# A change to a kernel

A Trainium2 kernel in raw Bass. Each change is traced through the code before it is run; then its result is given, and at the end why.

## The inputs

From the reference program:

~~~python
kernel_name = 'mk_flamingo_gated_d1_seqx_r4_ca9f71'
~~~

The reference program's inputs, by name, type and shape:

~~~text
x: float32 [4, 512, 256]
ctx_512: float32 [4, 1601, 128]
g_xattn: float32 [1]
g_ffn: float32 [1]
L0_xattn_Wk: float32 [256, 256]
L0_xattn_bk: float32 [256]
L0_xattn_Wq: float32 [256, 256]
L0_xattn_bq: float32 [256]
L0_xattn_Wv: float32 [256, 256]
L0_xattn_bv: float32 [256]
L0_xattn_Wck: float32 [128, 256]
L0_xattn_bck: float32 [256]
L0_xattn_Wcq: float32 [256, 256]
L0_xattn_bcq: float32 [256]
L0_xattn_Wcv: float32 [128, 256]
L0_xattn_bcv: float32 [256]
L0_xattn_Wp: float32 [256, 256]
L0_xattn_bp: float32 [256]
L0_ffn_sg: float32 [704, 256]
L0_ffn_su: float32 [704, 256]
L0_ffn_sd: float32 [256, 704]
L0_ffn_rg: float32 [7, 704, 256]
L0_ffn_ru: float32 [7, 704, 256]
L0_ffn_rd: float32 [7, 256, 704]
L0_ffn_wr: float32 [7, 256]
L0_ffn_rb: float32 [7]
~~~

## The kernel

This version passes the check below. Parts that the changes do not touch are left out, as marked.

~~~python
from contextlib import ExitStack
import numpy as np
import concourse.bass as bass
from concourse import mybir
F32 = mybir.dt.float32
BF16 = mybir.dt.bfloat16
U32 = mybir.dt.uint32
ACT = mybir.ActivationFunctionType
ALU = mybir.AluOpType
AX_X = mybir.AxisListType.X
P = 128
B, T, C = 4, 512, 256
TC, CC = 1601, 128
H, D = 16, 16
NB = 4
NU = B * H
TT = T // P
NT = B * TT
CT = -(-TC // P)
CTAIL = TC - (CT - 1) * P
VT = TT + CT
NE, I = 7, 704
TOP = 2
E8 = NE + 1
CH = I // 2
CUTS = [(c * CH + i, min(P, CH - i)) for c in range(2) for i in range(0, CH, P)]
IT = len(CUTS)
WHOLE, REST = divmod(I, P)
SHARED_CUTS = [(i, min(P, I - i)) for i in range(0, I, P)]
assert len(SHARED_CUTS) == IT == WHOLE + 1 and 2 * REST == P
WE = 4 * I + IT * C
NTOK = B * T
NSLOT = (NTOK * TOP + NE * (P - 1)) // P
SHARED = NE
ROUTE_WIDTHS = [P, P, P, NT, E8 * E8, NSLOT, NSLOT + 1, NT, 1]
ROUTE_COLS = sum(ROUTE_WIDTHS)
ROUTE_AT = [(sum(ROUTE_WIDTHS[:i]), sum(ROUTE_WIDTHS[:i + 1])) for i in range(len(ROUTE_WIDTHS))]
SCALE = float(D) ** -0.5
EPS = 1e-5
LOW = -1e30
KROWS = 6 * D
MROWS = 2
VW = 32
CHUNK = 512
NCH = TC // CHUNK
TAIL = TC - NCH * CHUNK
MAX_PIECES = [("cross", qt, j) for qt in range(TT) for j in range(NCH)] + [("tail",), ("pair",), ("self", 2), ("self", 3)]
NMAX = len(MAX_PIECES)
X, Y = True, False
GROUPS = [[(X, 0, 0), (X, 1, 512)], [(X, 2, 0), (Y, 0, 512)], [(Y, 1, 0), (Y, 3, 384), (Y, 2, 512)],
          [(X, 3, 0), (X, 4, 512)], [(X, 5, 0), (X, 6, 512)], [(X, 7, 0), (X, 8, 512)],
          [(X, 9, 0), (X, 10, 512)], [(X, 11, 0), (X, 12, 512)]]
BUFFER = [0, 1, 2, 3, 4, 1, 5, 3]
BUF_AT = [0, 1024, 2048, 2816, 3840, 4864]
BUF_END = 5888
NG = len(GROUPS)
BATCHES = [[(X, 0), (X, 1), (X, 2), (Y, 0)], [(X, 3), (X, 4), (X, 5), (Y, 1)],
           [(X, 6), (X, 7), (X, 8), (Y, 2)], [(X, 9), (X, 10), (X, 11), (X, 12)]]
AFTER = [1, 4, 5, 7]
NPV = 2 * len(BATCHES)
def half_batch(i):
    batch, half = divmod(i, 2)
    out = []
    for cross, kt in BATCHES[batch]:
        first = 0 if cross else kt * P
        out.append((cross, kt, max(first, half * T // 2), (half + 1) * T // 2, first))
    if i == 2:
        out.append((Y, TT - 1, (TT - 1) * P, T, (TT - 1) * P))
    return [t for t in out if t[2] < t[3]]
FREED = [-6, -2, -2, 0, -2, 2, 0, 4]
WHERE = {(c, kt): BUF_AT[BUFFER[g]] + c0 for g, grp in enumerate(GROUPS) for c, kt, c0 in grp}
NR = 3
CPAD = CT * P
HALF = NMAX // 2
MAXED = NMAX + HALF
LN_SUMS_AT, LN_STD_AT, LN_ROWS_AT = 12, 8, 4
def schedule():
    out = []
    for g in range(NG):
        tiles = [("score", g, i) for i in range(len(GROUPS[g]))]
        out += tiles[:1] + [("max", 2 * g)] + tiles[1:] + [("values", g - 3)]
        if g == 4:
            out.append(("norm",))
        if g == 6:
            out.append(("rows",))
        out.append(("max", 2 * g + 1))
    return out
XN_BANK = [0, 1, 4, 5, 6, 4, 5, 6]
SCALE_LAG = 5
REST_AT = 6
OUTPUTS_AT = 11
def run_steps(eng, step):
    step(0, 0, False, True, True)
    step(1, 1, True, True, True)
    turns = (NU - 2 - 2) // NR
    with eng.Fori(0, turns) as i:
        for r in range(NR):
            step(i * NR + (r + 2), (r + 2) % NR, True, True, True)
    for u in range(NR * turns + 2, NU):
        step(u, u % NR, True, u + 1 < NU, u + 2 < NU)
TURN_AT = [16, 10, 10, 10]
PREP_CHUNKS = [(0, 401), (401, 801), (801, 1201), (1201, 1601)]
def width(cross, kt):
    return T if cross else T - kt * P
PE_ORDER = schedule()
def program(nc, a):
    ctx = ExitStack()
    with ctx:
        def sb(name, shape, dt=F32):
            return ctx.enter_context(nc.sbuf_tensor(name, shape, dt))
        def sem(name):
            return ctx.enter_context(nc.semaphore(name))
        q_parts = nc.dram_tensor("q_parts", (NU, D, 3, 2 * T), BF16, kind="Internal").ap()
        k_parts = nc.dram_tensor("k_parts", (NU, D, 3, T + TC), BF16, kind="Internal").ap()
        xn_rows = nc.dram_tensor("xn_rows", (NTOK, C), F32, kind="Internal").ap()
        ps = ctx.enter_context(nc.psum_tensor("ps", [P, 7, 512], F32))
        ps7 = ctx.enter_context(nc.psum_tensor("ps7", [P, 512], F32))
        x = sb("x", [P, NT, C])
        xnT = sb("xnT", [P, 2, B * T])
        shared = sb("shared", [P, NT * C])
        xn = shared[:, :].rearrange("p (t c) -> p t c", t=NT)
        parts = [("values", NU * VT * D), ("big", B * TC), ("kst", NR * (T + CPAD) // 2), ("qst", NR * T),
                 ("vst", NR * VT * VW), ("wq", 6 * C), ("wck", C), ("wv", 2 * C), ("wcv", C), ("res", NB * 512)]
        place, end = {}, 0
        for part, n in parts:
            place[part] = (end, end + n)
            end += n
        arena = sb("arena", [P, max(end, (NE + 1) * WE)])
        def region(part):
            return arena[:, place[part][0]:place[part][1]]
        v_all = region("values").rearrange("p (u t d) -> p u t d", u=NU, t=VT)
        big = region("big")
        ctxT = big
        identb = sb("identb", [P, P], BF16)
        maskq = sb("maskq", [P, 2 * P], BF16)
        maskk = sb("maskk", [P, P], BF16)
        ident = sb("ident", [P, P])
        masks = region("qst")[:, 0:3 * P]
        wq = region("wq").rearrange("p (w k c) -> p w k c", w=3, k=2)
        wck = region("wck")
        wv = region("wv").rearrange("p (k c) -> p k c", k=2)
        wcv = region("wcv")
        wp = sb("wp", [P, 2, C])
        bqk = sb("bqk", [P, 4, 2])
        bv = sb("bv", [P, 3, C])
        gates = sb("gates", [P, 2])
        tg = sb("tg", [P, 2])
        wr = sb("wr", [P, 2, NE])
        rb = sb("rb", [P, E8])
        desc = sb("desc", [P, E8])
        st = sb("st", [P, NT, 6])
        mv = sb("mv", [P, NT, 2])
        sd = sb("sd", [P, NT])
        rs = sb("rs", [P, NT])
        work = sb("work", [P, 3 * 1024])
        cut = work[:, :].bitcast(BF16).rearrange("p (b i t) -> p b i t", b=NB, i=3)
        res = region("res").rearrange("p (b t) -> p b t", b=NB)
        qst = region("qst").bitcast(BF16).rearrange("p (r i t) -> p r i t", r=NR, i=2)
        kst = region("kst").bitcast(BF16).rearrange("p (r t) -> p r t", r=NR)
        vst = region("vst").rearrange("p (r t w) -> p r t w", r=NR, t=VT)
        pr = big[:, 0:BUF_END]
        mx = sb("mx", [P, TT, NCH + 1])
        mneg = sb("mneg", [P, 2, TT])
        mparts = sb("mparts", [P, 2, TT, MROWS], BF16)
        osb = work[:, 2 * T:3 * T]
        sums = sb("sums", [P, 2, TT, D + 1])
        rsum = sb("rsum", [P, 2, TT])
        yb = sb("yb", [P, 2, TT, D])
        router = sb("router", [P, 4 * NT * E8])
        lg, key, s1, s2 = [router[:, NT * E8 * i:NT * E8 * (i + 1)].rearrange("p (t e) -> p t e", t=NT)
                        for i in range(4)]
        wr_cols = yb.rearrange("p a b d -> p (a b d)")[:, 0:2 * VW].rearrange("p (k w) -> p k w", k=2)
        logit_rows = wp[:, :, :].rearrange("p k c -> p (k c)")
        took = key
# ... lines 175 to 184 left out
        def rt(*shape):
            n = int(np.prod(shape))
            o = rt_end[0]
            rt_end[0] += n
            assert rt_end[0] <= NE * WE
            v = arena[:, o:o + n]
            if len(shape) == 2:
                v = v.rearrange("p (a b) -> p a b", a=shape[0])
            if len(shape) == 3:
                v = v.rearrange("p (a b c) -> p a b c", a=shape[0], b=shape[1])
            return v
        rconst = rt(ROUTE_COLS)
        before, ones, slot_of, bounds, below, tile_no, tile_begin, token_no, spare_row = [
            rconst[:, c0:c1] for c0, c1 in ROUTE_AT]
# ... lines 199 to 214 left out
        LEAD = NT // 2
# ... lines 216 to 232 left out
        names = ("loaded early late masks_load x_first seq1 seq2 seq3 setup_done ln_done std_ready sqrt_done prep_mm prep_freed hi_done mid_done "
                 "split_done scr0 scr1 scr2 scr3 stack0 stack1 stack2 v_ready qk_done exp_done pv_done max_mm max_red "
                 "m_all m_hi m_split rows_tr rows_ready o_evac rest_added norm_mm sums_in rsum_ready y_parts y_done  dve_chain "
                 "pool_chain y_turned y_freed proj_mm xn_turned xn_freed x2_ready tanh_done bias_gated x_biased wr_ready logits_mm logits_out logits_turned gap_ready exp2_done "
                 "first_rows rows_out took_ready counts_mm counts_out lane_ready table_mm table_out "
                 "shared_load routed_load route_load up_mm silu_done h_done down_mm acc_done gathered0 gathered1 turned xT_ready "
                 "up2_mm silu2_done h2_done h_turned hT_ready down2_mm y_ready scattered based routed").split()
        S = {n: sem(n) for n in names}
# ... lines 241 to 245 left out
        def sequences(b0, b1):
            return (x[:, b0 * TT:b1 * TT, :], a["x"][b0 * T:b1 * T].rearrange("(t p) c -> p t c", p=P))
# ... lines 248 to 271 left out
        LOAD_AFTER = [*range(5), *range(6, 6 + 2 * (len(later_loads) - 5), 2)]
        EARLY, LOADED, MASKS, LATE = [16 * len(l) for l in (early_loads, weight_loads, mask_loads, late_loads)]
        def mixed(some, others):
            return [p for _, p in sorted([((i + 0.5) / len(l), p) for l in (some, others) for i, p in enumerate(l)])]
# ... lines 276 to 290 left out
        NSPLIT = len(split_of)
        FIRST = NSPLIT // B
        begin = [min(n for n, p in enumerate(pieces) if p[0] != "max" and p[1] == b) for b in range(B)]
        SETUP = begin[1] + 4
        turn_end = {b: 1 + max(n for n, p in enumerate(pieces) if p[:2] == ("turn", b)) for b in range(B)}
        def scratch(b, t, hf, c0, c1):
            dst, at = ((q_parts, 0), (q_parts, T), (k_parts, 0), (k_parts, T))[t]
            u0 = b * H + hf * (H // 2)
            return dst[u0:u0 + H // 2, :, :, at + c0:at + c1].rearrange("u d i c -> (u d) i c")
        def place_of(t):
            return (0, 1, 2) if t < 2 else (2, 1, 0)
        @block.sync
        def _(sp):
# ... lines 304 to 309 left out
            RUNS = ((0, 48), (48, 80), (80, 96))
            def stack_load(u, r, run, q):
                d0, d1 = RUNS[run]
                n = (d1 - d0) // D
                if q:
                    dst = qst[d0:d1, r, :, :].rearrange("p i t -> p (i t)")
                    src = q_parts[bass.ds(u, 1), :, 0:n, :]
                else:
                    dst = kst[d0:d1, r, 0:T + TC]
                    src = k_parts[bass.ds(u, 1), :, 3 - n:3, :]
                sp.dma_start(dst, src.rearrange("a d i t -> (a i) d t")).then_inc(stack[r], 16)
            def stack_loads(u, r):
                for run in range(3):
                    stack_load(u, r, run, True)
                    stack_load(u, r, run, False)
# ... lines 325 to 371 left out
        def _(pe):
            def layer_turn(bank, b, k):
                for t in range(TT):
                    mm = pe.transpose(bank[:, t * P:(t + 1) * P], xn[:, b * TT + t, k * P:(k + 1) * P], ident[:, :])
                return mm
# ... lines 377 to 399 left out
            def max_piece(v, r, c):
                n = v * NMAX + (c - 1 - MAXED)
                if not (isinstance(n, int) and n <= 0):
                    pe.wait_ge(S["max_red"], n)
                max_product(v, r, c, ps[:, 4 + c % 2, :]).then_inc(S["max_mm"], 1)
            pe.wait_ge(S["early"], EARLY)
            for n, p in enumerate(pieces):
# ... lines 407 to 409 left out
                b = p[1]
                if b > 0 and n == begin[b]:
                    pe.wait_ge(sequence[b], 48)
                if p[0] == "max":
                    _, v, c = p
                    if v == 0 and c == 0:
                        pe.wait_ge(S["pool_chain"], 6)
                        pe.wait_ge(S["setup_done"], 1)
# ... lines 418 to 461 left out
            def values(u, r, i):
                pe.wait_ge(S["exp_done"], u * NG + (AFTER[i // 2] + 1))
                for cross, kt, a0, a1, first in half_batch(i):
                    rest = cross and kt == CT - 1
                    kn = CTAIL if rest else P
                    q = 3 if rest or not cross else kt % 3
                    sums_of = (ps7 if rest else ps[:, 6, :])[32 * q:32 * q + VW, a0:a1]
                    c0 = WHERE[cross, kt] + a0 - first
                    mm = pe.matmul(sums_of, vst[0:kn, r, TT + kt if cross else kt, :], pr[0:kn, c0:c0 + a1 - a0],
                                   start=(i == 0 or rest), stop=(i >= NPV - 2), skip_group_check=True)
                mm.then_inc(S["pv_done"], 1)
            def max_rows(v):
                pe.wait_ge(S["m_split"], v + 1)
                for i in range(2):
                    for t in range(TT):
                        r = 64 + 32 * i
                        mm = pe.matmul(ps7[r:r + MROWS, t * P:(t + 1) * P], mparts[:, i, t, :], identb[:, :],
                                       start=True, stop=True)
                mm.then_inc(S["rows_tr"], 1)
            def step(u, r, prev, nxt, nxt2):
                for item in PE_ORDER:
                    if item[0] == "score":
                        g = item[1]
                        if item[2] == 0:
                            if g == 0:
                                pe.wait_ge(S["rows_ready"], u * 2 + 2)
                            if prev or g >= 2:
                                pe.wait_ge(S["exp_done"], u * NG + (g - 1))
                        score(u, r, g, item[2])
                    elif item[0] == "values":
                        if item[1] < 0 and prev:
                            values(u - 1, (r - 1) % NR, NPV + item[1])
                        elif item[1] >= 0:
                            if item[1] == 0:
                                pe.wait_ge(S["v_ready"], u + 1)
                                if prev:
                                    pe.wait_ge(S["o_evac"], u)
                            values(u, r, item[1])
                    elif item[0] == "norm" and prev:
                        norm(u)
                    elif item[0] == "rows" and nxt:
                        if prev:
                            pe.wait_ge(S["sums_in"], u)
                        max_rows(u + 1)
                    elif item[0] == "max":
                        c = item[1]
                        if c < HALF and nxt:
                            max_piece(u + 1, (r + 1) % NR, c + HALF)
                        elif c >= HALF and nxt2:
                            if c == HALF:
                                r2 = (r + 2) % NR
                                pe.wait_ge(stack[r2], (u + 2 - r2) * 32 + 96)
                            max_piece(u + 2, (r + 2) % NR, c - HALF)
            def norm(u):
                pe.wait_ge(S["rest_added"], u)
                for t in range(TT):
                    mm = pe.transpose(ps7[:, t * P:(t + 1) * P], osb[:, t * P:(t + 1) * P], ident[:, :])
                mm.then_inc(S["norm_mm"], 1)
# ... lines 520 to 526 left out
            def logits():
                pe.wait_ge(S["wr_ready"], 1)
                pe.wait_ge(S["xn_freed"], 2 * B)
                for k in range(2):
                    for b in range(B):
                        mm = pe.matmul(ps7[VW * b:VW * (b + 1), :], wr_cols[:, k, :], xnT[:, k, b * T:(b + 1) * T],
                                       start=(k == 0), stop=(k == 1), skip_group_check=True)
                mm.then_inc(S["logits_mm"], 1)
            def turn_logits():
                pe.wait_ge(S["logits_out"], 1)
                for t in range(TT):
                    mm = pe.transpose(ps7[:, t * P:(t + 1) * P], logit_rows[:, t * P:(t + 1) * P], ident[:, :])
                mm.then_inc(S["logits_turned"], 1)
            pe.wait_ge(S["late"], LATE)
            pe.wait_ge(S["y_done"], NU)
            for n in range(8):
                b, k = divmod(n, 2)
# ... lines 544 to 546 left out
            def project(b):
                pe.wait_ge(S["y_freed"], 2 * b + 2)
                for t in range(b * TT, (b + 1) * TT):
                    bk = ps[:, 4 + t % 3, 0:C]
                    if t >= 3:
                        pe.wait_ge(S["x2_ready"], t - 2)
                    for k in range(2):
                        mm = pe.matmul(bk, xnT[:, k, t * P:(t + 1) * P], wp[:, k, :], start=(k == 0), stop=(k == 1))
                    mm.then_inc(S["proj_mm"], 1)
            def turn_xn(b):
                pe.wait_ge(S["ln_done"], NT + TT * (b + 1))
                if b == 0:
                    pe.wait_ge(S["y_freed"], 8)
                else:
                    pe.wait_ge(S["x2_ready"], NT)
                for k in range(2):
                    if XN_BANK.index(XN_BANK[2 * b + k]) < 2 * b + k:
                        pe.wait_ge(S["xn_freed"], 1 + XN_BANK.index(XN_BANK[2 * b + k]))
                    layer_turn(ps[:, XN_BANK[2 * b + k], :], b, k).then_inc(S["xn_turned"], 1)
            def shared_up(tb, it0=0, it1=IT):
                for it in range(it0, it1):
                    k0 = tb * IT + it
                    if k0 >= 2:
                        pe.wait_ge(S["h_done"], k0 - 1)
                    elif k0 == 0:
                        pe.wait_ge(S["xn_freed"], 2)
                    for j, w0 in enumerate((it * P, I + REST + it * P) if it < WHOLE else (it * P,)):
                        for k in range(2):
                            mm = pe.matmul(ps[:, 2 * (k0 % 2) + j, :], wgus[:, k, w0:w0 + P],
                                           xnT[:, k, tb * T:(tb + 1) * T], start=(k == 0), stop=(k == 1))
                    mm.then_inc(S["up_mm"], 1)
            def shared_down(tb):
                if tb:
                    pe.wait_ge(S["acc_done"], tb)
                pe.wait_ge(S["h_done"], (tb + 1) * IT)
                for t in range(TT):
                    out = ps[:, 4 + t // 2, (t % 2) * C:(t % 2 + 1) * C]
                    for it, (i0, m) in enumerate(SHARED_CUTS):
                        mm = pe.matmul(out, hT[tb % 2][0:m, it, t * P:(t + 1) * P], wds[0:m, it, :],
                                       start=(it == 0), stop=(it == IT - 1))
                mm.then_inc(S["down_mm"], 1)
            def count_tokens():
                pe.wait_ge(S["took_ready"], 1)
                flat = took.rearrange("p t e -> p (t e)")
                pe.matmul(ps[:, 6, 0:NT * E8], before, flat, start=True, stop=True)
                mm = pe.matmul(ps[:, 6, NT * E8:2 * NT * E8], ones, flat, start=True, stop=True)
                mm.then_inc(S["counts_mm"], 1)
            def fill_table(c):
                for n in range(4 * c, 4 * c + 4):
                    pe.wait_ge(S["lane_ready"], n + 1)
                    for j in range(4):
                        mm = pe.matmul(ps7[:, 0:2 * NSLOT], in_lane[:, n % 2, j, :], row_in[:, 4 * (n % 4) + j, :],
                                       start=(n + j == 0), stop=(n == 7 and j == 3), skip_group_check=True)
                    mm.then_inc(S["table_mm"], 1)
            def turn_rows(i, b, bank=5):
                pe.wait_ge(gathered[b], (i - b) * 8 + 16)
                for k in range(2):
                    mm = pe.transpose(ps[:, bank, k * P:(k + 1) * P], xg[:, b, k * P:(k + 1) * P], ident[:, :])
                mm.then_inc(S["turned"], 1)
            def up(i, b, e):
                pe.wait_ge(S["xT_ready"], i + 1)
                for c in range(2):
                    for j in range(2):
                        for k in range(2):
                            o = (2 * j + k) * I + c * CH
                            mm = pe.matmul(ps[:, 2 * c + j, 0:CH], xgT[:, b, k, :], weights[:, bass.ds(e, 1), o:o + CH],
                                           start=(k == 0), stop=(k == 1))
                    mm.then_inc(S["up2_mm"], 1)
            def down(i, e):
                pe.wait_ge(S["hT_ready"], i * 2 + 2)
                if not (isinstance(i, int) and i == 0):
                    pe.wait_ge(S["y_ready"], i)
                for it, (i0, m) in enumerate(CUTS):
                    o = 4 * I + it * C
                    mm = pe.matmul(ps[:, 4, 0:C], hidT[0:m, it, :], weights[0:m, bass.ds(e, 1), o:o + C],
                                   start=(it == 0), stop=(it == IT - 1))
                mm.then_inc(S["down2_mm"], 1)
            def turn_hidden(i):
                for c in range(2):
                    pe.wait_ge(S["h2_done"], i * 2 + (c + 1))
                    bank = ps[:, 6, :] if c == 0 else ps7
                    for n, (i0, m) in enumerate(CUTS[3 * c:3 * c + 3]):
                        mm = pe.transpose(bank[0:m, n * P:(n + 1) * P], hid[:, c, i0 - c * CH:i0 - c * CH + m], ident[:, :])
                    mm.then_inc(S["h_turned"], 1)
            def expert_of(i):
                return pe.value_load(tile_expert[0:1, bass.ds(i, 1)], min_val=0, max_val=NE - 1)
            def turn(i, b, last):
                up(i, b, expert_of(i))
                down(i - 1, expert_of(i - 1))
                if not last:
                    turn_rows(i + 1, 1 - b)
                turn_hidden(i)
# ... lines 639 to 672 left out
        def _(act):
            def deviations(k, b0, b1):
                act.wait_ge(S["std_ready"], k)
                act.activation(sd[:, b0 * TT:b1 * TT], sd[:, b0 * TT:b1 * TT], ACT.Sqrt).then_inc(S["sqrt_done"], 1)
            def first_part(n):
                _, b, t, hf, c0, c1 = pieces[n]
                s = split_of[n]
                act.wait_ge(S["prep_mm"], n + 1)
                if s >= NB:
                    act.wait_ge(scr[s % NB], 16 * (s // NB))
                act.activation(cut[:, s % NB, place_of(t)[0], 0:c1 - c0], ps[:, n % 7, 0:c1 - c0], ACT.Identity,
                               bias=bqk[:, t, hf:hf + 1]).then_inc(S["hi_done"], 1)
            def second_part(n):
                _, b, t, hf, c0, c1 = pieces[n]
                s = split_of[n]
                act.wait_ge(S["prep_freed"], n + 1)
                act.activation(cut[:, s % NB, place_of(t)[1], 0:c1 - c0], res[:, s % NB, 0:c1 - c0], ACT.Copy
                               ).then_inc(S["mid_done"], 1)
# ... lines 691 to 704 left out
            def rows(v, r):
                act.wait_ge(S["rows_tr"], v + 1)
                for i in range(2):
                    p0 = 64 + 32 * i
                    act.activation(qst[KROWS:KROWS + MROWS, r, i, :], ps7[p0:p0 + MROWS, :], ACT.Copy
                                   ).then_inc(S["rows_ready"], 1)
            def sums_out(u):
                act.wait_ge(S["pv_done"], u * NPV)
                act.activation(osb[:, :], ps[:, 6, :], ACT.Copy).then_inc(S["o_evac"], 1)
            def step(u, r, prev, nxt, nxt2):
                for g in range(NG):
                    act.wait_ge(S["qk_done"], u * NG + (g + 1))
                    if prev or FREED[g] > 0:
                        act.wait_ge(S["pv_done"], u * NPV + FREED[g])
                    n = sum(width(c, kt) for c, kt, _ in GROUPS[g])
                    c0 = BUF_AT[BUFFER[g]]
                    act.activation(pr[:, c0:c0 + n],
                                   ps[:, 2 * (g % 2):2 * (g % 2) + 2, :].rearrange("p b n -> p (b n)")[:, 0:n],
                                   ACT.Exp, scale=SCALE).then_inc(S["exp_done"], 1)
                    if g == 2 and prev:
                        sums_out(u)
                    if g == 6 and nxt:
                        rows(u + 1, (r + 1) % NR)
            rows(0, 0)
# ... lines 729 to 734 left out
                act.wait_ge(S["y_turned"], n + 1)
                act.activation(xnT[:, k, b * T:(b + 1) * T], ps[:, n % 4, :], ACT.Copy).then_inc(S["y_freed"], 1)
            def xn_out(b):
                for n in (2 * b, 2 * b + 1):
                    act.wait_ge(S["xn_turned"], n + 1)
                    act.activation(xnT[:, n % 2, b * T:(b + 1) * T], ps[:, XN_BANK[n], :], ACT.Copy).then_inc(S["xn_freed"], 1)
            def shared_silu(tb):
                for it, (i0, m) in enumerate(SHARED_CUTS):
                    k0 = tb * IT + it
                    act.wait_ge(S["up_mm"], k0 + 1)
                    if k0 >= 2:
                        act.wait_ge(S["h_done"], k0 - 1)
                    else:
                        act.wait_ge(S["first_rows"], 16)
                    act.activation(sg[0:m, k0 % 2, :], ps[0:m, 2 * (k0 % 2), :], ACT.Silu).then_inc(S["silu_done"], 1)
            deviations(1 + B, 0, 1)
            deviations(2 + B, 1, 2)
            xn_out(0)
            deviations(3 + B, 2, 3)
            deviations(4 + B, 3, 4)
            shared_silu(0)
            for b in range(1, B):
                xn_out(b)
            act.wait_ge(S["logits_mm"], 1)
            act.activation(logit_rows, ps7[:, :], ACT.Copy).then_inc(S["logits_out"], 1)
            shared_silu(1)
            act.wait_ge(S["gap_ready"], 1)
            act.activation(e2[:, :], e2[:, :], ACT.Exp).then_inc(S["exp2_done"], 1)
            act.wait_ge(S["counts_mm"], 1)
            act.activation(running[:, 0, LEAD:, :].rearrange("p t e -> p (t e)"), ps[:, 6, NT * E8:2 * NT * E8], ACT.Copy
                           ).then_inc(S["counts_out"], 1)
            shared_silu(2)
            shared_silu(3)
            act.wait_ge(S["table_mm"], 8)
            act.activation(table, ps7[:, 0:NSLOT], ACT.Copy)
            act.activation(slot_weight[:, :], ps7[:, NSLOT:2 * NSLOT], ACT.Copy).then_inc(S["table_out"], 1)
            def turn(i):
                for c in range(2):
                    act.wait_ge(S["up2_mm"], i * 2 + (c + 1))
                    act.activation(gate_s[:, c, :], ps[:, 2 * c, 0:CH], ACT.Silu).then_inc(S["silu2_done"], 1)
                for c in range(2):
                    act.wait_ge(S["h_turned"], i * 2 + (c + 1))
                    bank = ps[:, 6, :] if c == 0 else ps7
                    m = CUTS[2][1]
                    act.activation(hidT[:, 3 * c:3 * c + 2, :].rearrange("p i t -> p (i t)"), bank[:, 0:2 * P], ACT.Copy)
                    act.activation(hidT[0:m, 3 * c + 2, :], bank[0:m, 2 * P:3 * P], ACT.Copy).then_inc(S["hT_ready"], 1)
            turn(0)
            with act.Fori(1, NSLOT) as i:
                turn(i)
        @block.gpsimd
        def _(pool):
            pool.memset(v_all[:, :, VT - 1, :], 0.0).then_inc(S["pool_chain"], 1)
            pool.wait_ge(S["pool_chain"], 1)
            pool.memset(vst[:, :, :, D + 1:VW], 0.0).then_inc(S["pool_chain"], 1)
            pool.wait_ge(S["pool_chain"], 2)
            pool.memset(vst[:, :, :, D:D + 1], 1.0).then_inc(S["pool_chain"], 1)
            pool.wait_ge(S["pool_chain"], 3)
            pool.memset(kst[0:KROWS, :, T + TC:T + CPAD], 0.0).then_inc(S["pool_chain"], 1)
            pool.wait_ge(S["pool_chain"], 4)
            pool.memset(kst[KROWS:KROWS + MROWS, :, 0:T + TC], 1.0).then_inc(S["pool_chain"], 1)
            pool.wait_ge(S["pool_chain"], 5)
            pool.memset(kst[KROWS:KROWS + MROWS, :, T + TC:T + CPAD], 0.0).then_inc(S["pool_chain"], 1)
            pool.wait_ge(S["pool_chain"], 6)
            for n, p in enumerate(pieces):
                if p[0] != "split":
                    continue
                _, b, t, hf, c0, c1 = p
                s = split_of[n]
                w = c1 - c0
                if s:
                    pool.wait_ge(S["split_done"], s)
                pool.wait_ge(S["mid_done"], s + 1)
                pool.tensor_tensor(cut[:, s % NB, place_of(t)[2], 0:w], res[:, s % NB, 0:w],
                                   cut[:, s % NB, place_of(t)[1], 0:w], ALU.subtract).then_inc(S["split_done"], 1)
            def value_copy(v, r):
                src = v_all[:, bass.ds(v, 1), :, :]
                pool.tensor_copy(vst[:, r:r + 1, :, 0:D], src).then_inc(S["v_ready"], 1)
            def head_output(u):
                v = u - 1
                dst = xn[:, bass.ds(v // H * TT, TT), bass.ds(v % H * D, D)]
                pool.wait_ge(S["y_parts"], u)
                pool.tensor_tensor(dst, yb[:, 0, :, :], yb[:, 1, :, :], ALU.add).then_inc(S["y_done"], 1)
            def step(u, r, prev, nxt, nxt2):
                if nxt:
                    if prev:
                        pool.wait_ge(S["pv_done"], u * NPV)
                    value_copy(u + 1, (r + 1) % NR)
                    pool.wait_ge(S["v_ready"], u + 2)
                if prev:
                    head_output(u)
                    pool.wait_ge(S["y_done"], u)
            pool.wait_ge(S["prep_freed"], len(pieces))
            value_copy(0, 0)
            pool.wait_ge(S["v_ready"], 1)
            pool.wait_ge(S["bias_gated"], 1)
            for t in range(NT):
                pool.tensor_tensor(x[:, t, :], x[:, t, :], bv[:, 2, :], ALU.add).then_inc(S["x_biased"], 1)
                pool.wait_ge(S["x_biased"], t + 1)
            run_steps(pool, step)
            head_output(NU)
            def gather(i):
                if i >= 2:
                    pool.wait_ge(S["turned"], i - 1)
                pool.indirect_dma_start(out=xg[:, i % 2, :], out_offset=None, in_=xn_rows,
                                        in_offset=bass.IndirectOffsetOnAxis(slot_table[:, i, 0:1], 0)
                                        ).then_inc(gathered[i % 2], 16)
            def scatter(i):
                if i:
                    pool.wait_ge(S["scattered"], i * 16)
                else:
                    pool.wait_ge(S["based"], 16 * B)
                pool.wait_ge(S["y_ready"], i + 1)
                pool.indirect_dma_start(out=a["out"], out_offset=bass.IndirectOffsetOnAxis(slot_table[:, i, 1:2], 0),
                                        in_=yt[:, i % 2, :], in_offset=None, compute_op=ALU.add).then_inc(S["scattered"], 16)
            pool.wait_ge(S["first_rows"], 16)
            pool.wait_ge(S["rows_out"], 16 * B)
            pool.wait_ge(S["routed"], 1)
            gather(0)
            gather(1)
            for i in range(NSLOT):
                if i + 2 < NSLOT:
                    gather(i + 2)
                scatter(i)
        @block.vector
        def _(dve):
            chain = [0]
            def link(ins):
                chain[0] += 1
                ins.then_inc(S["dve_chain"], 1)
                dve.wait_ge(S["dve_chain"], chain[0])
            def row_sums(t0, t1):
                for t in range(t0, t1 - 1):
                    dve.bn_stats(st[:, t, :], x[:, t, :])
                link(dve.bn_stats(st[:, t1 - 1, :], x[:, t1 - 1, :]))
            def variances(t0, t1):
                for t in range(t0, t1 - 1):
                    dve.bn_aggr(mv[:, t, :], st[:, t, :])
                link(dve.bn_aggr(mv[:, t1 - 1, :], st[:, t1 - 1, :]))
                dve.tensor_scalar(sd[:, t0:t1], mv[:, t0:t1, 1], EPS, None, ALU.add).then_inc(S["std_ready"], 1)
            def scale_rows(t):
                dve.tensor_scalar(xn[:, t, :], x[:, t, :], mv[:, t, 0:1], rs[:, t:t + 1],
                                  ALU.subtract, ALU.mult).then_inc(S["ln_done"], 1)
            def normalise(k, t0, t1):
                dve.wait_ge(S["sqrt_done"], k)
                link(dve.reciprocal(rs[:, t0:t1], sd[:, t0:t1]))
                for t in range(t0, t1):
                    scale_rows(t)
            def reduce_bank(v, c, out):
                piece = MAX_PIECES[c]
                if c == 0 and not (isinstance(v, int) and v == 0):
                    dve.wait_ge(S["m_all"], v)
                if piece[0] == "pair" and not (isinstance(v, int) and v == 0):
                    dve.wait_ge(S["m_split"], v)
                if piece[0] == "cross":
                    m = mx[:, piece[1], piece[2]:piece[2] + 1]
                elif piece[0] == "tail":
                    m, out = mx[:, :, NCH], out[:, 0:TT * TAIL].rearrange("p (q k) -> p q k", q=TT)
                elif piece[0] == "pair":
                    m, out = mneg[:, 0, 0:2], out.rearrange("p (q k) -> p q k", q=2)
                else:
                    m, out = mneg[:, 0, piece[1]:piece[1] + 1], out[:, 0:(piece[1] + 1) * P]
                return dve.tensor_reduce(m, out, AX_X, ALU.max)
            def reduce_piece(v, c):
                dve.wait_ge(S["max_mm"], v * NMAX + (c + 1 - MAXED))
                reduce_bank(v, c, ps[:, 4 + c % 2, :]).then_inc(S["max_red"], 1)
            def max_parts(v, i):
                if i == 0:
                    if not (isinstance(v, int) and v == 0):
                        dve.wait_ge(S["max_red"], v * NMAX + (NMAX - MAXED))
                    dve.tensor_reduce(mneg[:, 1, :], mx[:, :, :], AX_X, ALU.max).then_inc(S["m_all"], 1)
                if i == 1:
                    dve.wait_ge(S["m_all"], v + 1)
                    dve.tensor_scalar(mparts[:, :, :, 0], mneg[:, :, :], -1.0, None, ALU.mult).then_inc(S["m_hi"], 1)
                if i == 2:
                    dve.wait_ge(S["m_hi"], v + 1)
                    dve.scalar_tensor_tensor(out=mparts[:, :, :, 1], in0=mneg[:, :, :], scalar=-1.0,
                                             in1=mparts[:, :, :, 0], op0=ALU.mult, op1=ALU.subtract
                                             ).then_inc(S["m_split"], 1)
            dve.wait_ge(S["x_first"], 16)
            row_sums(0, TT)
            variances(0, TT)
            normalise(1, 0, TT)
            dve.wait_ge(S["early"], EARLY)
            dve.wait_ge(S["pool_chain"], 1)
            for n, p in enumerate(pieces):
                bk = ps[:, n % 7, :]
                b = p[1]
                for later in range(1, B):
                    ahead, t0 = begin[later] - n, later * TT
                    if ahead == LN_SUMS_AT:
                        dve.wait_ge(sequence[later], 48)
                    if 0 <= LN_SUMS_AT - ahead < TT:
                        row_sums(t0 + LN_SUMS_AT - ahead, t0 + LN_SUMS_AT - ahead + 1)
                    if ahead == LN_STD_AT:
                        variances(t0, t0 + TT)
                    if ahead == LN_ROWS_AT:
                        dve.wait_ge(S["sqrt_done"], 1 + later)
                        link(dve.reciprocal(rs[:, t0:t0 + TT], sd[:, t0:t0 + TT]))
                    if 0 <= LN_ROWS_AT - ahead < TT:
                        scale_rows(t0 + LN_ROWS_AT - ahead)
                if n == SETUP:
                    dve.wait_ge(S["loaded"], LOADED)
                    dve.wait_ge(S["masks_load"], MASKS)
                    dve.tensor_copy(maskq[:, :], masks[:, 0:2 * P])
                if n == SETUP + 1:
                    dve.tensor_copy(maskk[:, :], masks[:, 2 * P:3 * P])
                    dve.tensor_copy(identb[:, :], ident[:, :]).then_inc(S["setup_done"], 1)
                if n == SETUP + 12:
                    dve.wait_ge(S["tanh_done"], 1)
                    dve.tensor_scalar(bv[:, 2, :], bv[:, 2, :], tg[:, 0:1], None, ALU.mult).then_inc(S["bias_gated"], 1)
                dve.wait_ge(S["prep_mm"], n + 1)
                if p[0] == "max":
                    _, v, c = p
                    reduce_bank(v, c, bk).then_inc(S["prep_freed"], 1)
                    if (v, c) == (0, NMAX - 1):
                        dve.wait_ge(S["prep_freed"], n + 1)
                        for i in range(3):
                            max_parts(0, i)
                elif p[0] == "turn":
                    dve.tensor_copy(xnT[:, p[2], b * T:(b + 1) * T], bk).then_inc(S["prep_freed"], 1)
                elif p[0] == "split":
                    _, _, t, hf, c0, c1 = p
                    s = split_of[n]
                    dve.wait_ge(S["hi_done"], s + 1)
                    if s >= NB:
                        dve.wait_ge(S["split_done"], s - NB + 1)
                    dve.scalar_tensor_tensor(out=res[:, s % NB, 0:c1 - c0], in0=bk[:, 0:c1 - c0],
                                             scalar=bqk[:, t, hf:hf + 1], in1=cut[:, s % NB, place_of(t)[0], 0:c1 - c0],
                                             op0=ALU.add, op1=ALU.subtract).then_inc(S["prep_freed"], 1)
                else:
                    t = p[2]
                    kn = CTAIL if t == VT - 1 else P
                    dve.tensor_tensor(v_all[0:kn, b * H:(b + 1) * H, t, :],
                                      bk[0:kn, 0:C].rearrange("p (h d) -> p h d", h=H),
                                      bv[0:kn, 0 if t < TT else 1, :].rearrange("p (h d) -> p h d", h=H),
                                      ALU.add).then_inc(S["prep_freed"], 1)
            def add_rest(u):
                dve.wait_ge(S["o_evac"], u)
                dve.tensor_tensor(osb[0:VW, :], osb[0:VW, :], ps7[P - VW:P, :], ALU.add).then_inc(S["rest_added"], 1)
            def outputs(u, i):
                nm = ps7[:, :].rearrange("p (t q w) -> p t q w", t=TT, q=4)
                if i == 0:
                    dve.wait_ge(S["norm_mm"], u)
                    if not (isinstance(u, int) and u == 1):
                        dve.wait_ge(S["y_parts"], u - 1)
                    dve.tensor_copy(sums[:, 0, :, :], nm[:, :, 3, 0:D + 1])
                    dve.tensor_reduce(sums[:, 1, :, :], nm[:, :, 0:3, 0:D + 1].rearrange("p t q d -> p t d q"),
                                      AX_X, ALU.add).then_inc(S["sums_in"], 1)
                if i == 1:
                    dve.wait_ge(S["sums_in"], u)
                    dve.reciprocal(rsum[:, :, :], sums[:, :, :, D]).then_inc(S["rsum_ready"], 1)
                if i == 2:
                    dve.wait_ge(S["rsum_ready"], u)
                    if not (isinstance(u, int) and u == 1):
                        dve.wait_ge(S["y_done"], u - 1)
                    dve.tensor_tensor(yb[:, :, :, :], sums[:, :, :, 0:D],
                                      rsum[:, :, :].unsqueeze(3).to_broadcast([P, 2, TT, D]), ALU.mult
                                      ).then_inc(S["y_parts"], 1)
            def step(u, r, prev, nxt, nxt2):
                for c in range(NMAX):
                    if c < HALF and nxt:
                        reduce_piece(u + 1, c + HALF)
                    elif c >= HALF and nxt2:
                        reduce_piece(u + 2, c - HALF)
                    if nxt and HALF - 1 <= c < HALF + 2:
                        max_parts(u + 1, c - HALF + 1)
                    if prev and c == REST_AT:
                        add_rest(u)
                    if prev and OUTPUTS_AT <= c < OUTPUTS_AT + 3:
                        outputs(u, c - OUTPUTS_AT)
            run_steps(dve, step)
            add_rest(NU)
            for i in range(3):
                outputs(NU, i)
            def shared_hidden(tb, it0=0, it1=IT):
                if tb == 1 and it0 == 0:
                    dve.wait_ge(S["rows_out"], 16 * B)
                if tb >= 2:
                    dve.wait_ge(S["down_mm"], tb - 1)
                for it, (i0, m) in [*enumerate(SHARED_CUTS)][it0:it1]:
                    k0 = tb * IT + it
                    dve.wait_ge(S["silu_done"], k0 + 1)
                    up = ps[0:m, 2 * (k0 % 2) + 1, :] if it < WHOLE else ps[m:2 * m, 2 * (k0 % 2), :]
                    dve.tensor_tensor(hT[tb % 2][0:m, it, :], sg[0:m, k0 % 2, :], up,
                                      ALU.mult).then_inc(S["h_done"], 1)
            dve.wait_ge(S["late"], LATE)
            dve.wait_ge(S["y_done"], NU)
            link(dve.memset(wr_cols, 0.0))
            dve.tensor_copy(wr_cols[:, :, 0:NE], wr[:, :, :]).then_inc(S["wr_ready"], 1)
            dve.wait_ge(S["x_biased"], NT)
            def tail_stats(t):
                dve.wait_ge(S["x2_ready"], t + 1)
                if t % TT < TT - 1:
                    dve.bn_stats(st[:, t, :], x[:, t, :])
                else:
                    link(dve.bn_stats(st[:, t, :], x[:, t, :]))
                    variances(t + 1 - TT, t + 1)
            def tail_scale(t):
                if t % TT == 0:
                    dve.wait_ge(S["sqrt_done"], 1 + B + t // TT)
                    link(dve.reciprocal(rs[:, t:t + TT], sd[:, t:t + TT]))
                scale_rows(t)
            for t in range(NT):
                dve.wait_ge(S["proj_mm"], t + 1)
                dve.scalar_tensor_tensor(out=x[:, t, :], in0=ps[:, 4 + t % 3, 0:C], scalar=tg[:, 0:1], in1=x[:, t, :],
                                         op0=ALU.mult, op1=ALU.add).then_inc(S["x2_ready"], 1)
                if t >= 1:
                    tail_stats(t - 1)
                if t >= SCALE_LAG:
                    tail_scale(t - SCALE_LAG)
            tail_stats(NT - 1)
            for t in range(NT - SCALE_LAG, NT):
                tail_scale(t)
            shared_hidden(0)
            link(dve.memset(lg[:, :, NE:E8], -3e38))
            dve.wait_ge(S["late"], LATE)
            dve.wait_ge(S["logits_turned"], 1)
            for b in range(B):
                ins = dve.tensor_tensor(lg[:, b * TT:(b + 1) * TT, 0:NE],
                                        ps7.rearrange("p (t b w) -> p t b w", t=TT, b=B)[:, :, b, 0:NE],
                                        rb[:, 0:NE].unsqueeze(1).to_broadcast([P, TT, NE]), ALU.add)
            link(ins)
            def first_largest(src, m, s):
                full = [P, NT, E8]
                link(dve.tensor_reduce(m[:, :], src[:, :, :], AX_X, ALU.max))
                link(dve.tensor_tensor(s[:, :, :], src[:, :, :], m[:, :].unsqueeze(2).to_broadcast(full), ALU.is_equal))
                link(dve.tensor_tensor(key[:, :, :], s[:, :, :], desc[:, :].unsqueeze(1).to_broadcast(full), ALU.mult))
                link(dve.tensor_reduce(km[:, :], key[:, :, :], AX_X, ALU.max))
                link(dve.tensor_tensor(s[:, :, :], key[:, :, :], km[:, :].unsqueeze(2).to_broadcast(full), ALU.is_equal))
            first_largest(lg, m1, s1)
            shared_hidden(1, 0, 1)
            link(dve.scalar_tensor_tensor(out=lg[:, :, :], in0=s1[:, :, :], scalar=-3e38, in1=lg[:, :, :],
                                          op0=ALU.mult, op1=ALU.add))
            first_largest(lg, m2, s2)
            dve.tensor_tensor(took, s1, s2, ALU.add).then_inc(S["took_ready"], 1)
            dve.tensor_tensor(e2[:, :], m2[:, :], m1[:, :], ALU.subtract).then_inc(S["gap_ready"], 1)
            def token_weights():
                dve.wait_ge(S["exp2_done"], 1)
                link(dve.tensor_scalar(rd[:, :], e2[:, :], 1.0, None, ALU.add))
                link(dve.reciprocal(rd[:, :], rd[:, :]))
                link(dve.tensor_scalar(weight[:, 0, :], rd[:, :], tg[:, 1:2], None, ALU.mult))
                link(dve.tensor_tensor(weight[:, 1, :], weight[:, 0, :], e2[:, :], ALU.mult))
            def shared_out(tb):
                dve.wait_ge(S["down_mm"], tb + 1)
                for t in range(TT):
                    n = tb * TT + t
                    ins = dve.scalar_tensor_tensor(out=x[:, n, :], in0=ps[:, 4 + t // 2, (t % 2) * C:(t % 2 + 1) * C],
                                                   scalar=tg[:, 1:2], in1=x[:, n, :], op0=ALU.mult, op1=ALU.add)
                ins.then_inc(S["acc_done"], 1)
            def first_slots():
                link(dve.memset(running[:, :, 0:LEAD, :], 0.0))
                dve.wait_ge(S["counts_out"], 1)
                steps = [1 << i for i in range((NT - 1).bit_length())]
# ... lines 1088 to 1094 left out
                full = [P, E8, NT]
                link(dve.tensor_tensor(passed, sums_to[:, LEAD + NT - 1, :].unsqueeze(2).to_broadcast(full),
                                       bounds.unsqueeze(1).to_broadcast(full), ALU.is_gt))
                link(dve.tensor_reduce(ntiles, passed, AX_X, ALU.add))
                link(dve.tensor_tensor(earlier, ntiles.unsqueeze(1).to_broadcast([P, E8, E8]),
                                       below.rearrange("p (a b) -> p a b", a=E8), ALU.mult))
                link(dve.tensor_reduce(start, earlier, AX_X, ALU.add))
                full = [P, NSLOT, NE - 1]
                link(dve.tensor_tensor(reached, tile_no.unsqueeze(2).to_broadcast(full),
                                       start[:, 1:NE].unsqueeze(1).to_broadcast(full), ALU.is_ge))
                link(dve.tensor_reduce(expert_no, reached, AX_X, ALU.add))
                link(dve.tensor_copy(tile_expert[:, :], expert_no))
                link(dve.tensor_scalar(start, start, float(P), None, ALU.mult))
                link(dve.tensor_tensor(at, counts, start.unsqueeze(1).to_broadcast([P, NT, E8]), ALU.add))
                for k, s in enumerate((s1, s2)):
                    link(dve.tensor_tensor(taken, s, at, ALU.mult))
                    link(dve.tensor_reduce(slot[:, k, :], taken, AX_X, ALU.add))
            def table_parts(k):
                full = [P, NT, NSLOT + 1]
                link(dve.tensor_tensor(from_tile, slot[:, k, :].unsqueeze(2).to_broadcast(full),
                                       tile_begin.unsqueeze(1).to_broadcast(full), ALU.is_ge))
                link(dve.tensor_reduce(slot_tile[:, k, :], from_tile[:, :, 1:NSLOT + 1], AX_X, ALU.add))
                link(dve.scalar_tensor_tensor(out=lane[:, k, :], in0=slot_tile[:, k, :], scalar=-float(P), in1=slot[:, k, :],
                                              op0=ALU.mult, op1=ALU.add))
                if k:
                    dve.wait_ge(S["table_mm"], 4)
# ... lines 1121 to 1123 left out
                link(dve.tensor_tensor(row_in[:, :, 0:NSLOT], row_in[:, :, NSLOT:2 * NSLOT],
                                       token_no.unsqueeze(2).to_broadcast(full), ALU.mult))
                link(dve.tensor_tensor(row_in[:, :, NSLOT:2 * NSLOT], row_in[:, :, NSLOT:2 * NSLOT],
                                       weight[:, k, :].unsqueeze(2).to_broadcast(full), ALU.mult))
            def table_lanes(k, n0, n1):
                full = [P, 4, P]
                for n in range(n0, n1):
                    g = 4 * k + n
                    if g >= 2:
                        dve.wait_ge(S["table_mm"], g - 1)
                    dve.tensor_tensor(in_lane[:, g % 2], slot_of.unsqueeze(1).to_broadcast(full),
                                      lane[:, k, 4 * n:4 * n + 4].unsqueeze(2).to_broadcast(full), ALU.is_equal
                                      ).then_inc(S["lane_ready"], 1)
            def finish_table():
                dve.wait_ge(S["table_out"], 1)
                link(dve.tensor_scalar(empty, table, 0.0, spare_row, ALU.is_equal, ALU.mult))
                link(dve.scalar_tensor_tensor(out=result_at, in0=table, scalar=-1.0, in1=empty, op0=ALU.add, op1=ALU.add))
                link(dve.tensor_copy(slot_table[:, :, 1], result_at))
                link(dve.tensor_scalar(back, result_at, float(NTOK), -float(NTOK), ALU.is_ge, ALU.mult))
                link(dve.tensor_tensor(back, result_at, back, ALU.add))
                dve.tensor_copy(slot_table[:, :, 0], back).then_inc(S["routed"], 1)
            def rows_turned(i, b, bank=5):
                dve.wait_ge(S["turned"], i + 1)
                dve.tensor_copy(xgT[:, b, :, :].rearrange("p k t -> p (k t)"), ps[:, bank, 0:2 * P]).then_inc(S["xT_ready"], 1)
            def hidden(i):
                for c in range(2):
                    dve.wait_ge(S["silu2_done"], i * 2 + (c + 1))
                    dve.tensor_tensor(hid[:, c, :], gate_s[:, c, :], ps[:, 2 * c + 1, 0:CH], ALU.mult).then_inc(S["h2_done"], 1)
            def result(i, b, first):
                if not first:
                    dve.wait_ge(S["scattered"], i * 16 - 16)
                dve.wait_ge(S["down2_mm"], i + 1)
                dve.tensor_scalar(yt[:, b, :], ps[:, 4, 0:C], slot_weight[:, bass.ds(i, 1)], None, ALU.mult
                                  ).then_inc(S["y_ready"], 1)
            def turn(i, b, first):
                hidden(i)
                result(i - 1, 1 - b, first)
                rows_turned(i + 1, 1 - b)
# ... lines 1162 to 1188 left out
def kernel(**inputs):
# ... lines 1190 to 1193 left out
    def over(v, n):
        return np.broadcast_to(v.reshape(1, n), (P, n))
# ... lines 1196 to 1203 left out
    def expert_weights(g, u, d, cuts):
        dn = np.zeros((P, IT, C), np.float32)
        for it, (i0, m) in enumerate(cuts):
            dn[:m, it] = d.T[i0:i0 + m]
        gate, up = [w.T.reshape(2, P, I).transpose(1, 0, 2) for w in (g, u)]
        if cuts is CUTS:
            ups = [gate.reshape(P, 2 * I), up.reshape(P, 2 * I)]
        else:
            ups = [np.concatenate([gate, up[:, :, WHOLE * P:], up[:, :, :WHOLE * P]], axis=2).reshape(P, 4 * I)]
        return np.concatenate(ups + [dn.reshape(P, IT * C)], axis=1)
# ... lines 1214 to 1230 left out
    aps = {k: nc.dram_tensor("in_" + k, v.shape, F32, kind="ExternalInput").ap() for k, v in arrays.items()}
    aps["out"] = nc.dram_tensor("out", (NTOK + P, C), F32, kind="ExternalOutput").ap()
# ... lines 1233 to 1236 left out
~~~

## The check

Each version is built for the chip and then run in the instruction-level simulator with its race detector on. The run must end, and the outputs must be finite and agree with the reference within bounds. A version can fail by a data race, a semaphore race, a deadlock, NaN or inf, wrong values, a read of memory that it has not written, or a refusal by the build. The simulator fills memory that was never written with NaN and refuses most reads of bytes that still belong to an earlier tile.

## Change 1, to the kernel above

~~~diff
--- before.py
+++ after.py
@@ -88,7 +88,7 @@
 XN_BANK = [0, 1, 4, 5, 6, 4, 5, 6]
 SCALE_LAG = 5
 REST_AT = 6
-OUTPUTS_AT = 11
+OUTPUTS_AT = 10
 def run_steps(eng, step):
     step(0, 0, False, True, True)
     step(1, 1, True, True, True)
@@ -812,6 +812,9 @@
             def head_output(u):
                 v = u - 1
                 dst = xn[:, bass.ds(v // H * TT, TT), bass.ds(v % H * D, D)]
+                pool.wait_ge(S["rsum_ready"], u)
+                pool.tensor_tensor(yb[:, :, :, :], sums[:, :, :, 0:D],
+                                   rsum[:, :, :].unsqueeze(3).to_broadcast([P, 2, TT, D]), ALU.mult).then_inc(S["y_parts"], 1)
                 pool.wait_ge(S["y_parts"], u)
                 pool.tensor_tensor(dst, yb[:, 0, :, :], yb[:, 1, :, :], ALU.add).then_inc(S["y_done"], 1)
             def step(u, r, prev, nxt, nxt2):
@@ -983,13 +986,6 @@
                 if i == 1:
                     dve.wait_ge(S["sums_in"], u)
                     dve.reciprocal(rsum[:, :, :], sums[:, :, :, D]).then_inc(S["rsum_ready"], 1)
-                if i == 2:
-                    dve.wait_ge(S["rsum_ready"], u)
-                    if not (isinstance(u, int) and u == 1):
-                        dve.wait_ge(S["y_done"], u - 1)
-                    dve.tensor_tensor(yb[:, :, :, :], sums[:, :, :, 0:D],
-                                      rsum[:, :, :].unsqueeze(3).to_broadcast([P, 2, TT, D]), ALU.mult
-                                      ).then_inc(S["y_parts"], 1)
             def step(u, r, prev, nxt, nxt2):
                 for c in range(NMAX):
                     if c < HALF and nxt:
@@ -1000,11 +996,11 @@
                         max_parts(u + 1, c - HALF + 1)
                     if prev and c == REST_AT:
                         add_rest(u)
-                    if prev and OUTPUTS_AT <= c < OUTPUTS_AT + 3:
+                    if prev and OUTPUTS_AT <= c < OUTPUTS_AT + 2:
                         outputs(u, c - OUTPUTS_AT)
             run_steps(dve, step)
             add_rest(NU)
-            for i in range(3):
+            for i in range(2):
                 outputs(NU, i)
             def shared_hidden(tb, it0=0, it1=IT):
                 if tb == 1 and it0 == 0:
~~~

### Trace

1. The hunks in order.
 - `OUTPUTS_AT` goes from 11 to 10. DVE's `outputs(u, 0)` and `outputs(u, 1)` move to c = 10 and 11.
 - `head_output` on Pool gains a wait on `rsum_ready` >= u and a `tensor_tensor` multiply. The multiply reads `sums` and `rsum`, writes `yb` and increments `y_parts`.
 - DVE `outputs` loses the i == 2 branch: its waits on `rsum_ready` u and `y_done` u-1, its multiply into `yb` and its `y_parts` increment.
 - The DVE step window shrinks from 3 to 2 entries, and the final loop from `range(3)` to `range(2)`.

2. Constants. TT = 4, NCH = 3, so NMAX = 12 + 4 = 16 and HALF = 8. NU = 64 and NPV = 8. The window `OUTPUTS_AT <= c < OUTPUTS_AT + 2` gives c = 10 and 11, hence i = 0 and 1. Both remaining branches are called once per step with `prev`, and the last loop gives i = 0, 1 for u = 64. No branch is lost, and no call reaches a missing one.

3. Does the earlier slot break the order against `norm`? The PE order at g = 4 is score, max 8, scores, values(1), norm, max 9. At g = 5 comes max 10. DVE at c = 10 first reduces piece 10 where `nxt2` holds, then waits `norm_mm` >= u. The norm transposes precede max 10 on PE. They need `rest_added` u, which DVE gives at c = 6. Before norm, PE needs max 8 issued, and its `max_red` requirement lags the piece by two, so DVE has reached far enough before c = 10. The max parts occupy c = 7, 8, 9 and are all issued before c = 10. PE's `max_rows` at g = 6 waits `sums_in` u, which now comes earlier. No circle forms.

4. PSUM `ps7`. The only DVE reads in `outputs` are in i = 0, after `dve.wait_ge(S["norm_mm"], u)`. The next writer in a step is `max_rows(u + 1)` behind `pe.wait_ge(S["sums_in"], u)`. Both reads precede the increment: the copy, then the reduce that carries it. The Trainium skill's PSUM page calls the VectorE queue strict FIFO, so the copy does not follow the reduce. The new Pool instruction names only `sums`, `rsum` and `yb`, all `sb(...)` tensors, so the rule that GpSimd cannot touch PSUM is kept.

5. Operand legality. `sums[:, :, :, 0:D]` is [128, 2, 4, 16] with a row of 17; `rsum` broadcasts to [128, 2, 4, 16] with step 0 last; `yb` is the same shape. All are F32 with three free dimensions and start at partition 0. Pool already runs F32 `tensor_tensor` on slices with three free dimensions' worth of layout or fewer, and the multiply is an ordinary elementwise operation. No shape mismatch appears.

6. Are the multiply's inputs complete? Pool waits `rsum_ready` >= u. That increment sits on the reciprocal, issued behind `dve.wait_ge(S["sums_in"], u)`, which sits on the reduce writing `sums[:, 1]`. The copy writing `sums[:, 0]` carries no increment. It stands before the reduce in the FIFO, and DVE also waits for the reduce before the reciprocal. Thus at `rsum_ready` = 1 both halves and `rsum` are written, and likewise at 30 and 64.

7. Can DVE overwrite `sums` while Pool still reads it? This is the hazard the move creates, since reader and writer are now on different engines. For u = 2, `outputs(2, 0)` waits `y_parts` >= 1, now incremented by Pool's multiply for u = 1 on completion. For a middle u = 30 it waits 29, and for u = 64 it waits 63. u = 1 skips it because no earlier reader exists. The retained line closes it.

8. The same question for `rsum`. `outputs(u, 1)` has no direct wait on Pool. It follows `outputs(u, 0)` on the same queue, whose `y_parts` >= u-1 wait has passed. Pool's multiply u-1 has then finished reading `rsum`. Closed by the same line.

9. Can Pool overwrite `yb` while its own earlier add reads it? The removed DVE wait on `y_done` u-1 used to guard this. Pool's `step` ends with `pool.wait_ge(S["y_done"], u)` after `head_output(u)`, so multiply 2 comes after `y_done` = 1, and the final `head_output(NU)` comes after `y_done` >= 63 from step 63. Step 0 has `prev` False and makes no call. Closed.

10. Does the add read finished products? `pool.wait_ge(S["y_parts"], u)` lies between the multiply and the add. The Trainium skill's GPSIMD page warns that consecutive Pool instructions are no barrier between cores; here a semaphore wait separates them.

11. Semaphore counting. `y_parts` now has one incrementing engine, Pool, once per u, each separated by the wait of step 10. Its values run 1..64. The DVE wait for u-1 can be met only by increments up to that one. `rsum_ready` is incremented by DVE once per u, and the next increment needs `y_parts` of the current u, so it is at most u when Pool checks. `y_done` remains at one increment per u.

12. Deadlock between the engines. Pool step u: wait `pv_done` 8u (PE values 7 of u-1, issued at g = 2), `value_copy(u + 1)`, then `head_output(u)` waiting `rsum_ready` u from DVE step u at c = 11. DVE step u at c = 10 needs `y_parts` u-1, from Pool step u-1, which needs `rsum_ready` u-1, already given in DVE step u-1. PE step u+1 needs `v_ready` u+2, issued by Pool step u before its `head_output`. Each dependency points backwards. In step 63 `nxt` is False, so Pool skips the copy, and DVE's `outputs(63, 0)` has only `norm_mm` 63 and `y_parts` 62 to meet. The tail, `head_output(64)`, needs `rsum_ready` 64 from DVE's last loop, which needs `y_parts` 63.

13. Removed `y_done` wait: does later DVE work rely on it? `link(dve.memset(wr_cols, 0.0))` overwrites `yb`, but stands behind `dve.wait_ge(S["y_done"], NU)`. That also covers Pool's last reads of `sums` and `rsum`, and Pool's writes to `xn` before `scale_rows`. The PE epilogue and lines 175 to 184 are left out; any wait there on `sums_in` or `y_parts` still receives the same totals.

14. Values. The product and sum formulas are unchanged in F32 on Pool, with the same operands, so no precision is newly lost.

15. Weighing. The riskiest new access is Pool's read of `sums` and `rsum` against DVE's rewrite for the next head. It is closed by `dve.wait_ge(S["y_parts"], u - 1)`, with `yb` reuse closed by Pool's `y_done` wait. No fault is found in the printed lines, so the version is forecast to pass.

Verdict before the run: it passes the check (chance of passing: 93 in 100).

### Result

The version passed the check.

## Why change 1 passed

A near version deadlocked:

~~~text
DeadlockException: Deadlock detected!
simulate(): machine quiescent with 15 timeline(s) still parked — deadlock:
  Core 0: PE waits for DVE, DVE waits for PE.
  The program has branches, so an instruction said to be still to come may never run.
  Core 0: PE is stuck at I-972 (EventSemaphore, just before kernel.py:478): sums_in (Sem138) is 0 and must be >= 1. DVE I-4801 (TensorReduce, kernel.py:981) would add 1, but co
~~~

From that version to this one:

~~~diff
--- before.py
+++ after.py
@@ -82,5 +82,5 @@
         if g == 4:
             out.append(("norm",))
-        if g == 5:
+        if g == 6:
             out.append(("rows",))
         out.append(("max", 2 * g + 1))
@@ -89,5 +89,5 @@
 SCALE_LAG = 5
 REST_AT = 6
-OUTPUTS_AT = 11
+OUTPUTS_AT = 10
 def run_steps(eng, step):
     step(0, 0, False, True, True)
@@ -813,4 +813,7 @@
                 v = u - 1
                 dst = xn[:, bass.ds(v // H * TT, TT), bass.ds(v % H * D, D)]
+                pool.wait_ge(S["rsum_ready"], u)
+                pool.tensor_tensor(yb[:, :, :, :], sums[:, :, :, 0:D],
+                                   rsum[:, :, :].unsqueeze(3).to_broadcast([P, 2, TT, D]), ALU.mult).then_inc(S["y_parts"], 1)
                 pool.wait_ge(S["y_parts"], u)
                 pool.tensor_tensor(dst, yb[:, 0, :, :], yb[:, 1, :, :], ALU.add).then_inc(S["y_done"], 1)
@@ -984,11 +987,4 @@
                     dve.wait_ge(S["sums_in"], u)
                     dve.reciprocal(rsum[:, :, :], sums[:, :, :, D]).then_inc(S["rsum_ready"], 1)
-                if i == 2:
-                    dve.wait_ge(S["rsum_ready"], u)
-                    if not (isinstance(u, int) and u == 1):
-                        dve.wait_ge(S["y_done"], u - 1)
-                    dve.tensor_tensor(yb[:, :, :, :], sums[:, :, :, 0:D],
-                                      rsum[:, :, :].unsqueeze(3).to_broadcast([P, 2, TT, D]), ALU.mult
-                                      ).then_inc(S["y_parts"], 1)
             def step(u, r, prev, nxt, nxt2):
                 for c in range(NMAX):
@@ -1001,9 +997,9 @@
                     if prev and c == REST_AT:
                         add_rest(u)
-                    if prev and OUTPUTS_AT <= c < OUTPUTS_AT + 3:
+                    if prev and OUTPUTS_AT <= c < OUTPUTS_AT + 2:
                         outputs(u, c - OUTPUTS_AT)
             run_steps(dve, step)
             add_rest(NU)
-            for i in range(3):
+            for i in range(2):
                 outputs(NU, i)
             def shared_hidden(tb, it0=0, it1=IT):
~~~

The easiest place to break is the ring between PE's `rows` item and DVE's `outputs(u, 0)`. DVE first reduces piece c, then runs `outputs(u, c - OUTPUTS_AT)`, whose last instruction increments `sums_in`. PE waits for `sums_in` before `max_rows(u + 1)`, so it must already have issued piece `OUTPUTS_AT`.

The near version had `if g == 5:` with `OUTPUTS_AT = 11`. PE's order there is max 10, `values` 2, `rows`, max 11. In step 1, DVE at c = 11 needs `max_mm` >= 3·16 + 4 − 24 = 28. PE has given 16 in step 0 and 11 in step 1, 27 in all, and parks on `sums_in` >= 1. The message names that wait and the DVE `TensorReduce` that would add 1. DVE's own parked wait is cut off in the print, so that half follows from the code.

Here `if g == 6:` puts `rows` after max 12, and `OUTPUTS_AT = 10` needs only piece 10. Either line alone would break this ring; `g == 5` with 10 is not run.

The moved multiply is closed separately. `dve.wait_ge(S["y_parts"], u - 1)` protects `sums`, and through queue order `rsum`; Pool's `pool.wait_ge(S["y_done"], u)` protects `yb`. The rule is from the code: a wait must not precede, on its own queue, work its incrementer needs first.

On a chip. No chip run of this version is shown, and a pass in the simulator leaves that open.

The trace in hindsight. The forecast was right. Steps 7 to 9 decided the moved multiply: `sums`, `rsum` and `yb` each have a wait before reuse. Step 3 decided the deadlock question, but briefly: it noted that `max_rows` at g = 6 waits for `sums_in`, without setting that wait against max 12 and the piece 10 that DVE reduces first. The pass settles, for the simulator, the doubt over the operands of Pool's new `tensor_tensor` in step 5 and the cycle questions of step 12. Step 13 touched left-out lines, the epilogue and lines 175 to 184, and rested only on the unchanged totals. The trace named no second fault.

To carry over. When the slot of a consumer's result or of the producer's wait for it moves in interleaved schedules, list what each queue must finish before that slot and check that no item lies behind the wait it feeds. When a multiply moves to another engine, find again the wait that guards each buffer's reuse.
